# A change to a kernel

A Trainium2 kernel in raw Bass. Each change is traced through the code before it is run; then its result is given, and at the end why.

## The inputs

The reference program's inputs, by name, type and shape:

~~~text
L0_attn_a_x: float32 [16, 256, 128]
L0_attn_a_Wq: float32 [128, 128]
L0_attn_a_bq: float32 [128]
L0_attn_a_Wk: float32 [128, 128]
L0_attn_a_bk: float32 [128]
L0_attn_a_Wv: float32 [128, 128]
L0_attn_a_bv: float32 [128]
L0_attn_a_W1: float32 [128, 128]
L0_attn_a_b1: float32 [128]
L0_attn_a_W2: float32 [512, 128]
L0_attn_a_b2: float32 [512]
L0_attn_a_W3: float32 [128, 512]
L0_attn_a_b3: float32 [128]
L0_attn_b_Wq: float32 [128, 128]
L0_attn_b_bq: float32 [128]
L0_attn_b_Wk: float32 [2, 128, 128]
L0_attn_b_bk: float32 [2, 128]
L0_attn_b_Wv: float32 [2, 128, 128]
L0_attn_b_bv: float32 [2, 128]
L0_attn_b_Wo: float32 [128, 128]
L0_attn_b_bo: float32 [128]
L0_attn_b_ln_g: float32 [128]
L0_attn_b_ln_b: float32 [128]
L0_ffn_router_w: float32 [8, 128]
L0_ffn_w1: float32 [8, 512, 128]
L0_ffn_w2: float32 [8, 128, 512]
L1_attn_a_in_proj_w: float32 [512, 128]
L1_attn_a_conv_w: float32 [256, 1, 4]
L1_attn_a_x_proj_w: float32 [96, 256]
L1_attn_a_dt_proj_w: float32 [256, 64]
L1_attn_a_dt_proj_b: float32 [256]
L1_attn_a_A_log: float32 [256, 16]
L1_attn_a_D: float32 [256]
L1_attn_a_out_proj_w: float32 [128, 256]
L1_attn_b_W_qkv: float32 [128, 384]
L1_attn_b_W_proj: float32 [128, 128]
L1_attn_b_b_proj: float32 [128]
L1_attn_b_lambda_q1: float32 [4]
L1_attn_b_lambda_k1: float32 [4]
L1_attn_b_lambda_q2: float32 [4]
L1_attn_b_lambda_k2: float32 [4]
L1_attn_b_subln_w: float32 [8]
L1_ffn_Wg: float32 [128, 8]
L1_ffn_W1: float32 [8, 128, 256]
L1_ffn_W2: float32 [8, 256, 128]
L2_attn_a_W_in: float32 [512, 128]
L2_attn_a_W_x: float32 [34, 256]
L2_attn_a_W_dt: float32 [256, 1]
L2_attn_a_b_dt: float32 [256]
L2_attn_a_A_log: float32 [256, 16]
L2_attn_a_B_bias: float32 [16]
L2_attn_a_C_bias: float32 [16]
L2_attn_a_B_norm_w: float32 [16]
L2_attn_a_C_norm_w: float32 [16]
L2_attn_a_rope_freqs: float32 [8]
L2_attn_a_D: float32 [256]
L2_attn_a_W_out: float32 [128, 256]
L2_attn_b_W_Q: float32 [128, 1024]
L2_attn_b_W_K: float32 [128, 1024]
L2_attn_b_W_V: float32 [128, 1024]
L2_attn_b_gn_weight: float32 [128]
L2_attn_b_gn_bias: float32 [128]
L2_ffn_signatures_raw: float32 [64, 128]
L2_ffn_knot_values: float32 [8]
L2_ffn_temperature: float32 [1]
L2_ffn_compress_w1: float32 [128, 32]
L2_ffn_compress_b1: float32 [32]
L2_ffn_compress_w2: float32 [32, 2]
L2_ffn_compress_b2: float32 [2]
L2_ffn_spline_w1: float32 [64, 2, 16]
L2_ffn_spline_b1: float32 [64, 16]
L2_ffn_spline_w2: float32 [64, 16, 1]
L2_ffn_spline_b2: float32 [64, 1]
L2_ffn_directions: float32 [64, 128]
L2_ffn_norm_gamma: float32 [128]
L2_ffn_norm_beta: float32 [128]
L2_ffn_output_scale: float32 [1]
L3_attn_a_q_w: float32 [128, 128]
L3_attn_a_kv_w: float32 [16, 128]
L3_attn_a_proj_w: float32 [128, 128]
L3_attn_a_proj_b: float32 [128]
L3_attn_b_Wq: float32 [128, 128]
L3_attn_b_bq: float32 [128]
L3_attn_b_Wk: float32 [128, 128]
L3_attn_b_bk: float32 [128]
L3_attn_b_Wv: float32 [128, 128]
L3_attn_b_bv: float32 [128]
L3_attn_b_Wo: float32 [128, 128]
L3_attn_b_bo: float32 [128]
L3_attn_b_g1: float32 [128]
L3_attn_b_be1: float32 [128]
L3_attn_b_W1: float32 [128, 512]
L3_attn_b_b1: float32 [512]
L3_attn_b_W2: float32 [512, 128]
L3_attn_b_b2: float32 [128]
L3_attn_b_g2: float32 [128]
L3_attn_b_be2: float32 [128]
L3_ffn_router_w: float32 [8, 128]
L3_ffn_router_b: float32 [8]
L3_ffn_w1: float32 [8, 1024, 128]
L3_ffn_b1: float32 [8, 1024]
L3_ffn_w2: float32 [8, 128, 512]
L3_ffn_b2: float32 [8, 128]
~~~

## The kernel

This version passes the check below. Parts that the changes do not touch are left out, as marked.

~~~python
from contextlib import ExitStack
import numpy as np
import concourse.bass as bass
from concourse import mybir
F32 = mybir.dt.float32
BF16 = mybir.dt.bfloat16
U32 = mybir.dt.uint32
I32 = mybir.dt.int32
ALU = mybir.AluOpType
ACT = mybir.ActivationFunctionType
AX = mybir.AxisListType
P = 128
BATCH, SEQ, D = 16, 256, 128
# ... lines 14 to 18 left out
BPG = GROUP // SEQ
# ... lines 20 to 38 left out
    def sem(self, name):
        self.sems.append(self.stack.enter_context(self.nc.semaphore(f"{self.name}_{name}")))
        return self.sems[-1]
    def clear(self):
        for sem in self.sems:
# ... lines 44 to 60 left out
def load_first(nc, k):
    NT, NC = 64, 8
    NS = NC + NT
    PART = TILES // 4
    with Scope(nc, "load") as s:
# ... lines 66 to 70 left out
        def _(sp):
# ... lines 72 to 75 left out
            sp.dma_start(k.ident[:], k.dram["c_ident"]).then_inc(ident_loaded, 16)
# ... lines 77 to 338 left out
def softmax8(nc, k, name, top2_first, bias=None):
    with Scope(nc, name) as s:
# ... lines 341 to 343 left out
        top = s.sb("top", [P, TILES])
# ... lines 345 to 351 left out
        def _(dve):
# ... lines 353 to 360 left out
            nc.vector.tensor_tensor(shifted[:], logits, per_tile(top[:]), ALU.subtract).then_inc(shift_ready, 1)
# ... lines 362 to 380 left out
def sparse_experts(nc, k, name, consts, choices, up_chunks, chunks, gated=False):
    HT = TILES // 2
    per_group = 10 if choices == 2 else 12
    NH = -(-(choices * HT + 7) // per_group) * per_group
    NT, NG = 2 * NH, 2 * NH // per_group
    UP = up_chunks * P
    before, carry, carry8, steps, tile_no = (consts[f"c_{n}"] for n in ("before", "carry16", "carry8", "steps", "tile_no"))
    with Scope(nc, name) as s:
        mask, incl, pos = s.sb("mask", [P, 2, 8, HT]), s.sb("incl", [P, 2, 8, HT]), s.sb("pos", [P, 2, 8, HT])
        reach, tiles, ends, base = s.sb("reach", [P, 16, HT]), s.sb("tiles", [P, 16]), s.sb("ends", [P, 16]), s.sb("base", [P, 16])
# ... lines 391 to 419 left out
        landed = [[s.sem(f"landed{i}{part}") for part in range(2)] for i in range(2)]
# ... lines 421 to 428 left out
        def since(engine, sem, count):
            if count > 0:
                engine.wait_ge(sem, count)
# ... lines 432 to 575 left out
        def _(pool):
# ... lines 577 to 589 left out
            for n in range(2 * choices * HT):
                h = n // (choices * HT)
                if n % (choices * HT) == 0:
                    for i in range(2):
                        pool.wait_ge(kept[i], 16 * (NG // 2 // 2) * (h + 1))
# ... lines 595 to 598 left out
        def _(sp):
# ... lines 600 to 602 left out
            def load(g):
# ... lines 604 to 607 left out
                for part in range(2):
                    some = slice(part * half, (part + 1) * half)
                    sp.dma_start(xin[g % 2][:, some, :], rows(k.slots_x, g)[:, some, :]).then_inc(landed[g % 2][part], 16)
# ... lines 611 to 618 left out
        def _(pe):
# ... lines 620 to 637 left out
            def turn(j):
                g, i = divmod(j, per_group)
                part, rest = divmod(i, per_group // 2)
                if rest == 0:
                    pe.wait_ge(landed[g % 2][part], 16 * (g // 2 + 1))
                since(pe, xt_ready, j - 1)
                nc.tensor.transpose(turned[j % 2][:], xin[g % 2][:, i, :], k.ident[:]).then_inc(turned_up, 1)
# ... lines 645 to 672 left out
def sorted_experts(nc, k, name, consts, up_chunks, chunks, gated=False):
    NT = 2 * TILES + 7
    PAIRS, SPAN = 2 * TILES, 8
    RING, LAG = 12, 10
# ... lines 677 to 679 left out
    before, carry, steps, tile_no, pair_no, lane, tile_start, spare = (consts[f"c_{n}"] for n in (
        "before", "not_first_tile", "steps32", "tile_no71", "pair_no", "lane", "tile_start", "spare_row"))
    spare_lane, own_no = consts["c_spare_lane"], consts["c_own_no"]
    with Scope(nc, name) as s:
        incl, pos, reach = (s.sb(n, [P, 8, TILES]) for n in ("incl", "pos", "reach"))
        mask = s.sb("mask", [P, 8, TILES], BF16)
        tiles, ends, base = s.sb("tiles", [P, 8]), s.sb("ends", [P, 8]), s.sb("base", [P, 8])
# ... lines 687 to 699 left out
        both = [buf.rearrange("p (t c d) -> p t c d", c=2, d=D) for buf in (flat(k.XN[:]), k.XNT[:])]
# ... lines 701 to 730 left out
        def since(engine, sem, count):
            if count > 0:
                engine.wait_ge(sem, count)
# ... lines 734 to 860 left out
        def _(act):
            def scale(g):
                act.wait_ge(hot, g + 1)
                nc.scalar.activation(in_tile[g % 4][:, 0].rearrange("p h j l -> p (h j l)"), raw[g % 4].rearrange("p h j l -> p (h j l)"),
                                     ACT.Copy, scale=own_no[:, 0:1]).then_inc(scaled, 1)
# ... lines 866 to 879 left out
            nc.scalar.copy(before16[:], before[:]).then_inc(cast, 1)
# ... lines 881 to 963 left out
        def _(pe):
# ... lines 965 to 994 left out
            def turn(j):
                pe.wait_ge(gathered[j % RING], 16 * (moved[j % RING] + j // RING + 1))
                since(pe, xt_ready, j - 1)
                nc.tensor.transpose(turned[j % 2], xin[j % RING], k.ident[:]).then_inc(turned_up, 1)
# ... lines 999 to 1053 left out
def claim_by_capacity(nc, k, name):
    cap = TOKENS // 8
    BITS = 30
    with Scope(nc, name) as s:
        before, carry, weight = s.sb("before", [P, P]), s.sb("carry", [P, 8 * TILES]), s.sb("weight", [P, 8, TILES])
# ... lines 1059 to 1079 left out
        def _(sp):
            sp.dma_start(same[:], k.dram["c_same_expert"]).then_inc(loaded, 16)
            sp.dma_start(before[:], k.dram["c_before"]).then_inc(loaded, 16)
# ... lines 1083 to 1153 left out
        def _(pe):
# ... lines 1155 to 1162 left out
            nc.tensor.transpose(floors_ps[:], lines[:], k.ident[0:8, 0:8]).then_inc(floored, 1)
# ... lines 1164 to 1184 left out
def l0_attn_a(nc, k, name):
    PAIRS = BATCH // 2
    with Scope(nc, name) as s:
# ... lines 1188 to 1214 left out
        def since(engine, sem, count):
            if not isinstance(count, int) or count > 0:
                engine.wait_ge(sem, count)
# ... lines 1218 to 1221 left out
        def _(pe):
# ... lines 1223 to 1239 left out
            def mix(u, m):
                since(pe, mixed, u - m)
                pe.wait_ge(exped, u + 1)
                for kt in range(TPB):
                    nc.tensor.matmul(den_ps[m], k.ones[:], e[m][:, kt, :], start=(kt == 0), stop=(kt == TPB - 1))
                for kt in range(TPB):
                    last = nc.tensor.matmul(o_ps[m], qkv[m][:, kt, 2 * D:3 * D], e[m][:, kt, :], start=(kt == 0), stop=(kt == TPB - 1))
                last.then_inc(summed, 1)
# ... lines 1248 to 1338 left out
        def _(dve):
# ... lines 1340 to 1347 left out
            def scale(u, m):
# ... lines 1349 to 1384 left out
def l0_attn_b(nc, k, name):
    QK = 3 * D
    HD = 8
    PAIRS = BATCH // 2
    with Scope(nc, name) as s:
# ... lines 1390 to 1412 left out
        turned_o, ont_ready, y_ready, done = s.sem("turned_o"), s.sem("ont_ready"), s.sem("y_ready"), s.sem("done")
# ... lines 1414 to 1421 left out
        def since(engine, sem, count):
            if not isinstance(count, int) or count > 0:
                engine.wait_ge(sem, count)
# ... lines 1425 to 1437 left out
        def _(pe):
# ... lines 1439 to 1446 left out
            def take_from_state(u, m):
                pe.wait_ge(done, u + 1)
# ... lines 1449 to 1494 left out
        def _(act):
# ... lines 1496 to 1509 left out
            def keep_out(u, m):
                act.wait_ge(turned_o, u + 1)
                nc.scalar.activation(ont[m][:], turned_o_ps[m], ACT.Identity, bias=w["L0b_be"][:], scale=w["L0b_g"][:]).then_inc(ont_ready, 1)
# ... lines 1513 to 1531 left out
            act.sem_inc(done, 2)
# ... lines 1533 to 1536 left out
        def _(dve):
# ... lines 1538 to 1547 left out
            def scale(u, m):
# ... lines 1549 to 1571 left out
            def add_out(u, m):
# ... lines 1573 to 1575 left out
                nc.vector.tensor_tensor(x, x, o_ps[m], ALU.add).then_inc(done, 1)
# ... lines 1577 to 1603 left out
def l3_attn_b(nc, k, name):
    HD, CH = 8, 4
    PAIRS = BATCH // 2
    with Scope(nc, name) as s:
# ... lines 1608 to 1639 left out
        def since(engine, sem, count):
            if not isinstance(count, int) or count > 0:
                engine.wait_ge(sem, count)
# ... lines 1643 to 1652 left out
        def _(pe):
# ... lines 1654 to 1659 left out
            def first_out(u, m):
# ... lines 1661 to 1665 left out
                for t in range(TPB):
                    last = nc.tensor.matmul(y_ps[m][:, t, :], ctxt[m][:, t * P:(t + 1) * P], w["L3b_wo"][:], start=False, stop=True,
                                            skip_group_check=True)
# ... lines 1669 to 1731 left out
        def _(act):
# ... lines 1733 to 1748 left out
            def keep_rows(u, m):
                act.wait_ge(turned_a, u + 1)
                nc.scalar.activation(at[m][:], turned_a_ps[m], ACT.Identity, bias=w["L3b_be1"][:], scale=w["L3b_g1"][:]).then_inc(at_ready, 1)
# ... lines 1752 to 1783 left out
        def _(dve):
# ... lines 1785 to 1800 left out
            def scale(u, m):
# ... lines 1802 to 1854 left out
def l3_attn_a(nc, k, name):
    H, HD, WIN = 16, 8, 32
    WPT, WPG = P // WIN, SEQ // WIN
    HB = P // WIN
    AH = 8
    with Scope(nc, name) as s:
# ... lines 1861 to 1868 left out
        p, top, den = s.two("p", [P, TPB * H, WIN]), s.sb("top", [P, TPB * H]), s.two("den", [P, TPB * H])
        pt, o, ot = s.sb("pt", [P, TPB, H // HB, P]), s.sb("o", [P, TPB * H, HD]), s.sb("ot", [P, SEQ])
# ... lines 1871 to 1875 left out
        turned_o, ot_ready, y_up, added = s.sem("turned_o"), s.sem("ot_ready"), s.sem("y_up"), s.sem("added")
# ... lines 1877 to 1888 left out
        def since(engine, sem, count):
            if not isinstance(count, int) or count > 0:
                engine.wait_ge(sem, count)
        @block.tensor
        def _(pe):
# ... lines 1894 to 1906 left out
            def project_out(u):
                since(pe, added, u)
                nc.tensor.matmul(y_ps[:, 0:SEQ], k.ones_row[0:1, 0:P], w["L3a_bo"][:], start=True, stop=False, skip_group_check=True)
                pe.wait_ge(ot_ready, u + 1)
                for t in range(TPB):
                    last = nc.tensor.matmul(y_ps[:, t * D:(t + 1) * D], ot[:, t * P:(t + 1) * P], w["L3a_wo"][:], start=False, stop=True,
                                            skip_group_check=True)
# ... lines 1914 to 1925 left out
            def mix(u, m):
                pe.wait_ge(vals_ready, u + 1)
                since(pe, o_ready, u)
                pe.wait_ge(pt_ready, u + 1)
                for t in range(TPB):
                    for c in range(H // HB):
                        for i in range(WPT):
                            last = nc.tensor.matmul(o_ps[i * WIN:(i + 1) * WIN, 0, t * D + c * HB * HD:t * D + (c + 1) * HB * HD],
                                                    pt[:, t, c, i * WIN:(i + 1) * WIN], vals[m][:, t * WPT + i, :], start=True, stop=True)
                last.then_inc(o_up, 1)
# ... lines 1936 to 1976 left out
        def _(act):
# ... lines 1978 to 1987 left out
            def step(i, par):
# ... lines 1989 to 1995 left out
                if has(i + 1):
                    act.wait_ge(shifted, i + 2)
                    nc.scalar.activation(p[1 - par][:], p[1 - par][:], ACT.Exp, scale=HD ** -0.5).then_inc(exped, 1)
                if has(i):
                    act.wait_ge(turned_o, i + 1)
                    nc.scalar.copy(ot[:], o_ps[:, 1, :]).then_inc(ot_ready, 1)
# ... lines 2002 to 2005 left out
        def _(dve):
# ... lines 2007 to 2012 left out
            def shift(u, m):
# ... lines 2014 to 2017 left out
                nc.vector.tensor_tensor(p[m][:], scores, per_row(top[:], WIN), ALU.subtract).then_inc(shifted, 1)
# ... lines 2019 to 2053 left out
class StateScan:
    def __init__(self, nc, k, s, delta, dx, a, b_spare=()):
# ... lines 2056 to 2069 left out
        self.part_ready, self.remains_ready = s.sem("part_ready"), s.sem("remains_ready")
# ... lines 2071 to 2086 left out
    def sp_rows(self, sp, g, bc_ready, low=None):
# ... lines 2088 to 2117 left out
    def act_state(self, act, g, par, n, first):
        for i in range(CHH):
            if 2 * n + i > 2 or not first:
                act.wait_ge(self.h_ready, g * (2 * NST) + (2 * n + i - 2))
            self.nc.scalar.activation(self.da_half(g, n, i)[:, :, 1:], self.delta[par][:, i, :].rearrange("p (b t) -> p b t", b=BPG)[:, :, 1:],
                                      ACT.Exp, scale=self.a[:, i * NST + n:i * NST + n + 1]).then_inc(self.da_ready, 1)
# ... lines 2124 to 2141 left out
    def pool_split(self, pool, par, piece):
        nc = self.nc
        part, remains = divmod(piece, 2)
        source, rows = self.rest[32 * part:32 * part + 32, 0:GROUP - END], self.parts[par][32 * part:32 * part + 32, 0:GROUP - END]
        pool.drain()
        if remains:
            nc.gpsimd.tensor_tensor(self.rest[32 * part + 32:32 * part + 64, 0:GROUP - END], source, rows, ALU.subtract)
        else:
            copy = nc.gpsimd.tensor_copy(rows, source)
            if part == 2:
                copy.then_inc(self.split_ready, 1)
        pool.drain()
    def act_parts(self, act, q):
        par = q % 2
        for part in range(3):
            rows = slice(32 * part, 32 * part + 32)
            if part > 0:
                act.wait_ge(self.remains_ready, 2 * (q - 1) + part)
            copy = self.nc.scalar.copy(self.parts[par][rows, 0:GROUP - END], self.rest[rows, 0:GROUP - END])
            copy.then_inc(self.part_ready if part < 2 else self.split_ready, 1)
    def pool_remains(self, pool, q, part):
        rows = slice(32 * part, 32 * part + 32)
        pool.wait_ge(self.part_ready, 2 * (q - 1) + part + 1)
        if part == 1:
            pool.wait_ge(self.split_ready, q)
        pool.drain()
        self.nc.gpsimd.tensor_tensor(self.rest[32 * part + 32:32 * part + 64, 0:GROUP - END], self.rest[rows, 0:GROUP - END],
                                     self.parts[q % 2][rows, 0:GROUP - END], ALU.subtract).then_inc(self.remains_ready, 1)
        pool.drain()
    def dve_split(self, dve, par):
        for part in range(3):
            source, rows = self.rest[32 * part:32 * part + 32, 0:GROUP - END], self.parts[par][32 * part:32 * part + 32, 0:GROUP - END]
            dve.drain()
            copy = self.nc.vector.tensor_copy(rows, source)
            if part == 2:
                copy.then_inc(self.split_ready, 1)
            else:
                dve.drain()
                self.nc.vector.tensor_tensor(self.rest[32 * part + 32:32 * part + 64, 0:GROUP - END], source, rows, ALU.subtract)
# ... lines 2181 to 2190 left out
    def dve_state(self, dve, g, par, n, first):
# ... lines 2192 to 2200 left out
        elif g + 1 < GROUPS:
# ... lines 2202 to 2209 left out
def l1_attn_a(nc, k, name):
    R, TAPS = 64, 4
    with Scope(nc, name) as s:
# ... lines 2213 to 2234 left out
        def since(engine, sem, count):
            if count > 0:
                engine.wait_ge(sem, count)
# ... lines 2238 to 2240 left out
        def _(pe):
# ... lines 2242 to 2272 left out
            def project_out(q):
                pe.wait_ge(scan.y_ready, q + 1)
                for i in range(CHH):
                    for t in range(GT):
                        last = nc.tensor.matmul(aux[:, 1, t * P:(t + 1) * P], y[:, i, t * P:(t + 1) * P], w["L1a_wout"][:, i * D:(i + 1) * D],
                                                start=(i == 0 and t == 0), stop=(i == 1), skip_group_check=True)
# ... lines 2279 to 2364 left out
        def _(act):
# ... lines 2366 to 2396 left out
            def log_term(q):
                nc.scalar.activation(soft[:], soft[:], ACT.Exp, scale=-1.0)
# ... lines 2399 to 2443 left out
        def _(dve):
# ... lines 2445 to 2462 left out
            for i in range(CHH):
                for j in range(TAPS):
                    nc.vector.tensor_scalar(taps[:, i, j, :], k.ident[:], w["L1a_conv"][:, i * TAPS + j:i * TAPS + j + 1], None, ALU.mult)
                last = nc.vector.tensor_scalar(direct[:, i, :], k.ident[:], w["L1a_d"][:, i:i + 1], None, ALU.mult)
# ... lines 2467 to 2488 left out
def l2_attn_a(nc, k, name):
# ... lines 2490 to 2496 left out
    with Scope(nc, name) as s:
# ... lines 2498 to 2535 left out
        def since(engine, sem, count):
            if count > 0:
                engine.wait_ge(sem, count)
        @block.tensor
        def _(pe):
# ... lines 2541 to 2597 left out
            def project_out(q):
                pe.wait_ge(scan.y_ready, q + 1)
                pe.wait_ge(root_ready, min(q + 3, GROUPS))
                for i in range(CHH):
                    for t in range(GT):
                        last = nc.tensor.matmul(aux[:, 1, t * P:(t + 1) * P], y[:, i, t * P:(t + 1) * P], w["L2a_wout"][:, i * D:(i + 1) * D],
                                                start=(i == 0 and t == 0), stop=(i == 1), skip_group_check=True)
# ... lines 2605 to 2708 left out
        def _(act):
# ... lines 2710 to 2718 left out
            def count_turns(q):
# ... lines 2720 to 2722 left out
                nc.scalar.activation(ang[:], cum[:], ACT.Identity, bias=w["c_phase"][:], scale=freq[:])
                act.drain()
                nc.scalar.activation(turns[:], ang[:], ACT.Identity, bias=round_up[:], scale=1.0 / TURN)
# ... lines 2726 to 2729 left out
            def weigh(q):
                since(act, lam_up, q)
                nc.scalar.activation(lam[LAM:F, :].rearrange("p (b t) -> p b t", b=BPG)[:, :, 1:],
                                     ssm[LAM:F, :].rearrange("p (b t) -> p b t", b=BPG)[:, :, 1:], ACT.Tanh, scale=0.5).then_inc(lam_ready, 1)
# ... lines 2734 to 2756 left out
            def log_term(q):
                nc.scalar.activation(size, size, ACT.Exp, scale=-1.0)
                act.drain()
                nc.scalar.activation(size, size, ACT.Ln, bias=1.0).then_inc(soft_ready, 1)
            def root(q):
# ... lines 2762 to 2765 left out
                nc.scalar.activation(rinv[:], rinv[:], ACT.Exp, scale=-0.5).then_inc(root_ready, 1)
# ... lines 2767 to 2841 left out
        def _(dve):
# ... lines 2843 to 2907 left out
            for i in range(CHH):
                nc.vector.tensor_scalar(direct[:, i, :], k.ident[:], w["L2a_d"][:, i:i + 1], None, ALU.mult)
            nc.vector.tensor_scalar(minus[:], k.ident[:], -1.0, None, ALU.mult).then_inc(diag_ready, 1)
# ... lines 2911 to 2957 left out
def l2_attn_b(nc, k, name):
    H, ROT = 8, 64
# ... lines 2960 to 2962 left out
    UNITS = 2 * BPG
    AW = P + SEQ
    GN = D // 16
    with Scope(nc, name) as s:
# ... lines 2967 to 2987 left out
        def since(engine, sem, count):
            if count > 0:
                engine.wait_ge(sem, count)
        @block.tensor
        def _(pe):
# ... lines 2993 to 3011 left out
            def score(n, r):
                u = n * UNITS + r
# ... lines 3014 to 3020 left out
            def mix(n, r):
                g, p = divmod(n, PAIRS)
                u = n * UNITS + r
                i, b = divmod(r, BPG)
                h = 2 * p + i
                pe.wait_ge(a_ready, u + 1)
                if p == 0 and r == 0:
                    pe.wait_ge(v_ready, (g + 1) * 2 * GT)
                    since(pe, o_read, g)
                for col, row_tile, key_tile in ((0, 0, 0), (P, 1, 0), (2 * P, 1, 1)):
                    last = nc.tensor.matmul(o_ps[:, b * TPB + key_tile, :], a[u % 4][:, col:col + P],
                                            v[g % 2][:, b * TPB + row_tile, h * D:(h + 1) * D],
                                            start=(h == 0 and b == 0 and col == 0), stop=(h == H - 1), skip_group_check=True)
                last.then_inc(mixed, 1)
# ... lines 3035 to 3042 left out
            for n in range(ALL):
# ... lines 3044 to 3052 left out
                mix(n, 0)
# ... lines 3054 to 3056 left out
                mix(n, 1)
# ... lines 3058 to 3060 left out
                mix(n, 2)
                if more:
                    project_v(g + 1, 2 * p + 1)
                mix(n, 3)
        @block.scalar
        def _(act):
            def keep_passed(n, i):
                act.wait_ge(pass_up, n + 1)
                since(act, a_up, (n - 1) * UNITS)
# ... lines 3070 to 3075 left out
            def keep_v(g, j):
                t, half = divmod(j, 2)
                act.wait_ge(v_up, g * 2 * GT + j + 1)
                since(act, mixed, (g - 1) * PAIRS * UNITS)
# ... lines 3080 to 3110 left out
        def _(dve):
# ... lines 3112 to 3127 left out
            def decay(n, r):
                u = n * UNITS + r
# ... lines 3130 to 3132 left out
            def centre(g):
                dve.wait_ge(mixed, (g + 1) * PAIRS * UNITS)
# ... lines 3135 to 3147 left out
            def scale(g):
# ... lines 3149 to 3166 left out
            for n in range(ALL):
# ... lines 3168 to 3182 left out
                if g > 0:
                    if p == 0:
                        spread_of(g - 1)
                    if p == 2:
                        scale(g - 1)
# ... lines 3188 to 3191 left out
            scale(GROUPS - 1)
            add_out(GROUPS - 1)
def l2_ffn(nc, k, name):
    NT, NC, KN = 64, 8, 8
    NS = NC + NT
    PER = NT // NC
# ... lines 3198 to 3200 left out
    UNITS = GROUP // SEQ
    with Scope(nc, name) as s:
# ... lines 3203 to 3213 left out
        top, cluster, member = s.sb("top", [P, TILES]), s.sb("cluster", [P, TILES, NC]), s.sb("member", [P, TILES, PER])
# ... lines 3215 to 3218 left out
        pt = s.two("pt", [P, UNITS * P])
        sp, mag = s.two("sp", [P, GT, 2, G2]), s.two("mag", [P, GT])
# ... lines 3221 to 3235 left out
        def since(engine, sem, count):
            if count > 0:
                engine.wait_ge(sem, count)
        @block.tensor
        def _(pe):
# ... lines 3241 to 3248 left out
            def turn(g):
# ... lines 3250 to 3252 left out
                for u in range(UNITS):
                    first = g * GT + u * TPB
                    last = nc.tensor.transpose(turned[g % 2][:, u * P:(u + 1) * P], k.PICK[:, first:first + TPB, :].rearrange("p t n -> p (t n)"), k.ident[:])
                last.then_inc(turned_up, 1)
            def fetch_rows(g):
                pe.wait_ge(pt_ready, g + 1)
                since(pe, rows_used, g - 1)
                for u in range(UNITS):
# ... lines 3261 to 3280 left out
        def _(act):
            def calibrate(came, first):
                nc.scalar.activation(at[:], came, ACT.Sigmoid, scale=temp[:])
# ... lines 3284 to 3286 left out
                for j in range(KN - 1):
                    nc.scalar.activation(over[j][:], at[:], ACT.Relu, scale=float(KN - 1), bias=w["c_minus_knot"][:, j:j + 1]).then_inc(over_ready, 1)
# ... lines 3289 to 3301 left out
            def keep_turned(g):
                act.wait_ge(turned_up, g + 1)
                since(act, rows_up, g - 1)
                nc.scalar.copy(pt[g % 2][:], turned[g % 2][:, 0:UNITS * P]).then_inc(pt_ready, 1)
            def centre(g):
                act.wait_ge(shift_ready, g + 1)
                for t in range(GT):
                    last = nc.scalar.activation(unit[g % 2][:, t, :], y[g % 2][:, t, :], ACT.Identity, scale=rstd[g % 2][:, t:t + 1], bias=shift[g % 2][:, t:t + 1])
# ... lines 3310 to 3343 left out
        def _(dve):
# ... lines 3345 to 3348 left out
            def calibrate(done):
                for j in range(KN - 1):
                    dve.wait_ge(over_ready, done + j + 1)
# ... lines 3352 to 3357 left out
            def first_largest(out):
                nc.vector.tensor_reduce(top[:], gates[:], AX.X, ALU.max)
                dve.drain()
                nc.vector.tensor_tensor(out[:], gates[:], per_tile(top[:], PER), ALU.is_equal)
# ... lines 3362 to 3364 left out
                nc.vector.tensor_reduce(top[:], out[:], AX.X, ALU.max)
                dve.drain()
                nc.vector.tensor_tensor(out[:], out[:], per_tile(top[:], PER), ALU.is_equal)
# ... lines 3368 to 3453 left out
def l1_attn_b(nc, k, name):
    H, HD, VD, VC = 16, 4, 8, 32
    UNITS, RING, ROWS, NG = 2 * BATCH, 4, 36, 4
# ... lines 3457 to 3461 left out
    with Scope(nc, name) as s:
        names = [("L1b_wqk", [P, 2 * D]), ("L1b_wv", [P, D]), ("L1b_wo", [P, D]), ("L1b_bo", [1, TPB * D]), ("L1b_lam", [P, 4 * HD]),
# ... lines 3464 to 3470 left out
        hi, mid, lo = [[spare[3 * c + part].bitcast(BF16) for c in range(16)] for part in range(3)]
# ... lines 3472 to 3476 left out
        top = [s.sb(f"top{i}", [P, TPB, 2, H // 2]) for i in range(2)]
        t_neg, (t_hi, t_mid, t_lo) = s.sb("t_neg", [H, SEQ]), [s.sb(f"t_{n}", [H, SEQ], BF16) for n in ("hi", "mid", "lo")]
# ... lines 3479 to 3483 left out
        ot = s.sb("ot", [P, SEQ])
        m_ps = [s.ps(f"m_ps{i}", [P, TPB, SEQ]) for i in range(3)]
        s_ps = [s.ps(f"s_ps{i}", [P, TPB, SEQ]) for i in range(3)]
        o_ps, misc = s.ps("o_ps", [P, TPB, SEQ]), s.ps("misc", [P, TPB, SEQ])
        exped, consts_ready, ones_ready, ones_in = s.sem("exped"), s.sem("consts_ready"), s.sem("ones_ready"), s.sem("ones_in")
        proj_up, hi_ready, rest_ready, lo_ready = (s.sem(n) for n in ("proj_up", "hi_ready", "rest_ready", "lo_ready"))
        v_up, v_kept, vx_ready = s.sem("v_up"), s.sem("v_kept"), s.sem("vx_ready")
        stored = [s.sem(f"stored{i}") for i in range(GROUPS)]
# ... lines 3492 to 3498 stand in the diff
        PREP = [(g, x) for g in range(GROUPS) for x in range(2)]
        def since(engine, sem, count):
            if not isinstance(count, int) or count > 0:
                engine.wait_ge(sem, count)
        def after(turn, n, units):
            return turn + (n + units) // RING, (n + units) % RING
        def exists(turn, n):
            return not isinstance(turn, int) or 0 <= turn * RING + n < UNITS
        def over_units(engine, step):
            for n in range(RING):
                step(0, n)
            with engine.Fori(1, UNITS // RING - 1) as turn:
                for n in range(RING):
                    step(turn, n)
            for n in range(RING):
                step(UNITS // RING - 1, n)
        @block.sync
        def _(sp):
            def store_parts(c):
# ... lines 3518 to 3520 left out
                for part, tiles in enumerate((hi, mid, lo)):
                    first, apart = ((part * 12, 4), (part * 4, 12))[x]
                    for r in range(3):
                        row = first + r * apart
                        dst = stacked[x][row:row + 4, :, g * GROUP:(g + 1) * GROUP].rearrange("d j t -> j d t")
                        sp.dma_start(dst, tiles[c]).then_inc(stored[g], 16)
            def load(u):
                b, i = divmod(u, 2)
                for rows, buf in zip(stacked, (qr[u % RING], kr[u % RING])):
                    for par in range(2):
# ... lines 3531 to 3538 stand in the diff
            sp.wait_ge(ones_ready, 1)
            for buf in kr:
                for r in (FIRST_TOP, 64 + FIRST_TOP):
# ... lines 3542 to 3552 left out
            for u in range(UNITS):
                if u + 3 < UNITS:
# ... lines 3555 to 3558 left out
                if u + 1 < UNITS:
# ... lines 3560 to 3563 left out
        def _(pe):
            pe.wait_ge(loaded, 16 * len(names))
            for c, (g, x) in enumerate(PREP):
# ... lines 3567 to 3601 left out
            def mix(turn, n, c, t):
                u = turn * RING + n
                if t == 0:
                    pe.wait_ge(e_ready, u * H + (4 * c + 4))
                    since(pe, mixed_ready, u * NG + c)
                    if c == 0:
                        pe.wait_ge(vx_ready, turn * 2 + (n // 2 + 1))
                for h in range(4 * c, 4 * c + 4):
                    r = h % 4 * VC
                    last = nc.tensor.matmul(o_ps[r:r + VC, 0, :], vx[n // 2][:, t, h, :], e[h][:, t, :], start=(t == 0), stop=(t == TPB - 1))
                if t == TPB - 1:
                    last.then_inc(o_up, 1)
            def turn_mixed(turn, n, c):
                pe.wait_ge(mixed_ready, (turn * RING + n) * NG + (c + 1))
                for t in range(TPB):
                    last = nc.tensor.transpose(misc[:, 0, t * P:(t + 1) * P], mixed[c % 2][:, t * P:(t + 1) * P], k.ident[:])
                last.then_inc(turned, 1)
# ... lines 3619 to 3636 stand in the diff
                u, b = turn * RING + n, turn * 2 + n // 2
# ... lines 3638 to 3684 stand in the diff
                max_maps(0, 1, m)
                if m == 2:
                    turn_tops(0, 0)
            pe.wait_ge(t_neg_ready, 1)
            over_units(pe, step)
            end = UNITS // RING - 1, RING - 1
            pe.wait_ge(num_ready, UNITS * NG - 2)
            turn_mixed(*end, 2)
            for t in range(TPB):
# ... lines 3694 to 3700 stand in the diff
            turn_o(BATCH - 1)
            project_o(BATCH - 1)
        @block.scalar
        def _(act):
            act.wait_ge(consts_ready, 1)
            nc.scalar.activation(lam[:], lam[:], ACT.Exp).then_inc(exped, 1)
            for c, (g, x) in enumerate(PREP):
                act.wait_ge(proj_up, c + 1)
                nc.scalar.copy(hi[c], flat(m_ps[c % 3][:])).then_inc(hi_ready, 1)
                if x == 1:
                    act.wait_ge(v_up, g + 1)
# ... lines 3712 to 3718 stand in the diff
            def keep_num(turn, n, c):
                act.wait_ge(turned, (turn * RING + n) * NG + (c + 1))
                nc.scalar.copy(num[n // 2][:, n % 2, :, 4 * c:4 * c + 4, :],
# ... lines 3722 to 3728 stand in the diff
                for h in range(H):
                    if h % 4 == 0:
# ... lines 3731 to 3760 stand in the diff
            keep_o(BATCH - 2)
            keep_o(BATCH - 1)
        @block.gpsimd
        def _(pool):
# ... lines 3765 to 3769 left out
                nc.gpsimd.tensor_tensor(lo[c], rest[c % 2], mid[c], ALU.subtract).then_inc(lo_ready, 1)
            def spread_v(b, par):
                nc.gpsimd.tensor_copy(vx[par][:, :, :, 0:VD], v[:, bass.ds(b * TPB, TPB), :].rearrange("p t (h d) -> p t h d", d=VD)).then_inc(vx_ready, 1)
            def split_tops(turn, n):
# ... lines 3774 to 3784 stand in the diff
                heads = num[par][:].rearrange("p i t h d -> p (i t h) d")
                since(pool, o_turned, b)
                pool.wait_ge(rden_ready, b + 1)
                nc.gpsimd.tensor_tensor(att[:].rearrange("p i n d -> p (i n) d"), heads[:, :, 0:VD], per_row(rden[:], VD), ALU.mult)
# ... lines 3789 to 3806 left out
            def step(turn, n):
                u, b = turn * RING + n, turn * 2 + n // 2
                if exists(*after(turn, n, 1)):
                    split_tops(*after(turn, n, 1))
                if n % 2 == 0:
                    if exists(*after(turn, n, 2)):
                        since(pool, o_up, u * NG)
                        pool.wait_ge(v_kept, GROUPS)
                        spread_v(b + 1, 1 - n // 2)
                    if exists(*after(turn, n, -2)):
                        subtract_maps(b - 1, 1 - n // 2)
                elif exists(*after(turn, n, -3)):
# ... lines 3819 to 3823 left out
        def _(dve):
# ... lines 3825 to 3849 left out
            def keep_max(turn, n, h):
                dve.wait_ge(m_up, (turn * RING + n) * H + (h + 1))
                nc.vector.tensor_reduce(top[n % 2][:, :, h % 2, h // 2], m_ps[BANK[n * H + h]][:], AX.X, ALU.max).then_inc(max_ready, 1)
            def invert(b, par, groups):
                dve.wait_ge(num_ready, groups)
                nc.vector.reciprocal(rden[:], num[par][:].rearrange("p i t h d -> p (i t h) d")[:, :, VD]).then_inc(rden_ready, 1)
            def mean_square(b):
                dve.wait_ge(sq_ready, b + 1)
                nc.vector.tensor_reduce(ms[:], sq, AX.X, ALU.add)
                dve.drain()
                nc.vector.tensor_scalar(ms[:], ms[:], 1.0 / VD, 1e-5, ALU.mult, ALU.add).then_inc(ms_ready, 1)
# ... lines 3861 to 3867 stand in the diff
                two_on = after(turn, n, 2)
                for h in range(H):
                    if exists(*two_on):
                        keep_max(*two_on, h)
                    if h == 9 and n % 2 == 0 and exists(*after(turn, n, -2)):
                        invert(b - 1, 1 - n // 2, u * NG)
                    if h == 15 and n % 2 == 0 and exists(*after(turn, n, -2)):
                        mean_square(b - 1)
                    if h == 13 and n % 2 == 0 and exists(*after(turn, n, -4)):
                        add_out(b - 2)
            for h in range(H):
                keep_max(0, 0, h)
            for h in range(H):
                keep_max(0, 1, h)
            over_units(dve, step)
            invert(BATCH - 1, 1, UNITS * NG)
# ... lines 3884 to 3889 left out
def layouts(inp):
# ... lines 3891 to 3954 left out
    both = lambda n: np.concatenate([a[f"L2_attn_a_{c}_{n}"][even_odd] for c in "BC"]).reshape(32, 1)
# ... lines 3956 to 3991 left out
    o["L1b_wo"], o["L1b_bo"] = a["L1_attn_b_W_proj"], np.tile(a["L1_attn_b_b_proj"], TPB).reshape(1, TPB * D)
# ... lines 3993 to 4019 left out
def build(nc, dram, out, plan):
    k = Core(nc, dram)
    with k.stack:
# ... lines 4023 to 4029 left out
        k.ones_row = k.keep("ones_row", [1, GROUP])
# ... lines 4031 to 4034 left out
        k.ident = k.keep("c_ident", [P, P])
# ... lines 4036 to 4059 left out
        for n, step in enumerate(plan):
# ... lines 4061 to 4081 left out
~~~

## The check

Each version is built for the chip and then run in the instruction-level simulator with its race detector on. The run must end, and the outputs must be finite and agree with the reference within bounds. A version can fail by a data race, a semaphore race, a deadlock, NaN or inf, wrong values, a read of memory that it has not written, or a refusal by the build. The simulator fills memory that was never written with NaN and refuses most reads of bytes that still belong to an earlier tile.

## Change 1, to the kernel above

~~~diff
--- before.py
+++ after.py
@@ -3492,7 +3492,8 @@
         landed = [s.sem(f"landed{i}") for i in range(RING)]
         tops_in = [s.sem(f"tops_in{i}") for i in range(2)]
         m_up, max_ready, s_up, e_ready = s.sem("m_up"), s.sem("max_ready"), s.sem("s_up"), s.sem("e_ready")
-        tops_up, t_neg_ready, t_lo_ready = s.sem("tops_up"), s.sem("t_neg_ready"), s.sem("t_lo_ready")
+        tops_up, t_neg_ready = s.sem("tops_up"), s.sem("t_neg_ready")
+        t_hi_ready, t_mid_ready, t_lo_ready = s.sem("t_hi_ready"), s.sem("t_mid_ready"), s.sem("t_lo_ready")
         o_up, mixed_ready, turned, num_ready = s.sem("o_up"), s.sem("mixed_ready"), s.sem("turned"), s.sem("num_ready")
         rden_ready, sq_ready, ms_ready, o_ready, o_turned, ot_ready, y_up, done = (s.sem(n) for n in ("rden_ready", "sq_ready", "ms_ready", "o_ready", "o_turned", "ot_ready", "y_up", "done"))
         block = s.block()
@@ -3531,8 +3532,8 @@
                         src = rows[:, i * H + par:(i + 1) * H:2, b * SEQ:(b + 1) * SEQ]
                         sp.dma_start(buf[par * 64:par * 64 + ROWS, :, :], src).then_inc(landed[u % RING], 16)
             def insert_tops(u):
-                sp.wait_ge(t_lo_ready, u + 1)
-                for part, tiles in enumerate((t_hi, t_mid, t_lo)):
+                for part, (tiles, part_ready) in enumerate(((t_hi, t_hi_ready), (t_mid, t_mid_ready), (t_lo, t_lo_ready))):
+                    sp.wait_ge(part_ready, u + 1)
                     for par in range(2):
                         row = par * 64 + FIRST_TOP + part
                         sp.dma_start(qr[u % RING][row:row + 1, :, :], tiles[par * 8:par * 8 + 8, :]).then_inc(tops_in[u % 2], 16)
@@ -3619,18 +3620,18 @@
             def turn_tops(turn, n):
                 pe.wait_ge(max_ready, (turn * RING + n) * H + H)
                 for t in range(TPB):
-                    last = nc.tensor.transpose(misc[0:H, 0, t * P:(t + 1) * P], top[n % 2][:, t, :, :].rearrange("p i m -> p (i m)"), k.ident[:])
+                    last = nc.tensor.transpose(misc[0:H, 1, t * P:(t + 1) * P], top[n % 2][:, t, :, :].rearrange("p i m -> p (i m)"), k.ident[:])
                 last.then_inc(tops_up, 1)
             def turn_o(b):
                 pe.wait_ge(o_ready, b + 1)
                 for t in range(TPB):
-                    last = nc.tensor.transpose(misc[:, 0, t * P:(t + 1) * P], o[:, t * H:(t + 1) * H, :].rearrange("p h d -> p (h d)"), k.ident[:])
+                    last = nc.tensor.transpose(misc[:, 1, t * P:(t + 1) * P], o[:, t * H:(t + 1) * H, :].rearrange("p h d -> p (h d)"), k.ident[:])
                 last.then_inc(o_turned, 1)
             def project_o(b):
                 pe.wait_ge(ot_ready, b + 1)
-                nc.tensor.matmul(misc[:, 0, :], k.ones_row[0:1, 0:P], w["L1b_bo"][:], start=True, stop=False, skip_group_check=True)
+                nc.tensor.matmul(misc[:, 1, :], k.ones_row[0:1, 0:P], w["L1b_bo"][:], start=True, stop=False, skip_group_check=True)
                 for t in range(TPB):
-                    last = nc.tensor.matmul(misc[:, 0, t * D:(t + 1) * D], ot[:, t * P:(t + 1) * P], w["L1b_wo"][:], start=False, stop=True,
+                    last = nc.tensor.matmul(misc[:, 1, t * D:(t + 1) * D], ot[:, t * P:(t + 1) * P], w["L1b_wo"][:], start=False, stop=True,
                                             skip_group_check=True)
                 last.then_inc(y_up, 1)
             def step(turn, n):
@@ -3638,47 +3639,28 @@
                 before, one_on, two_on = after(turn, n, -1), after(turn, n, 1), after(turn, n, 2)
                 finishing = n % 2 == 0 and exists(*after(turn, n, -4))
                 for m in range(H // 2):
+                    mixing = (*before, 3) if m < 2 else (turn, n, m // 2 - 1)
+                    mixed_last = (*before, 2 + m // 2) if m < 4 else (turn, n, m // 2 - 2)
                     score_maps(turn, n, m)
-                    mixing = (*before, 3) if m == 1 else (turn, n, m // 2 - 1) if m % 2 == 1 else None
-                    if mixing is not None and exists(*mixing[0:2]):
-                        mix(*mixing, 0)
+                    if m % 2 == 1 and exists(*mixing[0:2]):
+                        mix(*mixing, 1)
                     if exists(*two_on):
                         max_maps(*two_on, m)
-                    if mixing is not None and exists(*mixing[0:2]):
-                        mix(*mixing, 1)
-                    if m == 1 and exists(*before):
-                        pe.wait_ge(num_ready, u * NG - 2)
-                        turn_mixed(*before, 2)
-                    if m == 2 and exists(*one_on):
-                        since(pe, num_ready, u * NG - 1)
+                    if m % 2 == 0 and exists(*mixed_last[0:2]):
+                        since(pe, num_ready, u * NG + (m // 2 - 2))
+                        turn_mixed(*mixed_last)
+                    if m % 2 == 0 and exists(*mixing[0:2]):
+                        mix(*mixing, 0)
+                    if m == 1 and exists(*one_on):
+                        if n % 2 == 1 and exists(*after(turn, n, -5)):
+                            pe.wait_ge(done, b - 1)
+                        pe.wait_ge(t_neg_ready, u + 1)
                         turn_tops(*one_on)
-                    if m == 3:
-                        if exists(*before):
-                            if exists(*one_on):
-                                pe.wait_ge(t_neg_ready, u + 2)
-                            else:
-                                pe.wait_ge(num_ready, u * NG - 1)
-                            turn_mixed(*before, 3)
-                    if m == 4 and finishing:
-                        pe.wait_ge(num_ready, u * NG)
+                    if m == 3 and finishing:
+                        pe.wait_ge(t_neg_ready, u + 2)
                         turn_o(b - 2)
-                    if m == 5:
-                        if finishing:
-                            pe.wait_ge(ot_ready, b - 1)
-                        elif exists(*before):
-                            pe.wait_ge(num_ready, u * NG)
-                        else:
-                            pe.wait_ge(t_neg_ready, 2)
-                        turn_mixed(turn, n, 0)
-                    if m == 6 and finishing:
-                        pe.wait_ge(num_ready, u * NG + 1)
+                    if m == 5 and finishing:
                         project_o(b - 2)
-                    if m == 7:
-                        if finishing:
-                            pe.wait_ge(done, b - 1)
-                        else:
-                            pe.wait_ge(num_ready, u * NG + 1)
-                        turn_mixed(turn, n, 1)
             for m in range(H // 2):
                 max_maps(0, 0, m)
             for m in range(H // 2):
@@ -3694,7 +3676,6 @@
                 mix(*end, 3, t)
             pe.wait_ge(num_ready, UNITS * NG - 1)
             turn_mixed(*end, 3)
-            pe.wait_ge(num_ready, UNITS * NG)
             turn_o(BATCH - 2)
             project_o(BATCH - 2)
             pe.wait_ge(done, BATCH - 1)
@@ -3712,7 +3693,7 @@
                     nc.scalar.copy(v[:, g * GT:(g + 1) * GT, :].rearrange("p t d -> p (t d)"), flat(s_ps[g % 3][:])).then_inc(v_kept, 1)
             def split_tops(turn, n):
                 act.wait_ge(tops_up, turn * RING + (n + 1))
-                nc.scalar.activation(t_neg[:], misc[0:H, 0, :], ACT.Copy, scale=-1.0).then_inc(t_neg_ready, 1)
+                nc.scalar.activation(t_neg[:], misc[0:H, 1, :], ACT.Copy, scale=-1.0).then_inc(t_neg_ready, 1)
             def keep_mixed(turn, n, c):
                 act.wait_ge(o_up, (turn * RING + n) * NG + (c + 1))
                 nc.scalar.copy(mixed[c % 2][:], o_ps[:, 0, :]).then_inc(mixed_ready, 1)
@@ -3722,7 +3703,7 @@
                                misc[:, 0, :].rearrange("p (t h d) -> p t h d", t=TPB, h=4)[:, :, :, 0:VD + 1]).then_inc(num_ready, 1)
             def keep_o(b):
                 act.wait_ge(o_turned, b + 1)
-                nc.scalar.copy(ot[:], misc[:, 0, :]).then_inc(ot_ready, 1)
+                nc.scalar.copy(ot[:], misc[:, 1, :]).then_inc(ot_ready, 1)
             def step(turn, n):
                 u, b = turn * RING + n, turn * 2 + n // 2
                 before, one_on = after(turn, n, -1), after(turn, n, 1)
@@ -3731,30 +3712,29 @@
                         since(act, o_up, u * NG + (h // 4 - 3))
                     act.wait_ge(s_up, u * H + (h + 1))
                     nc.scalar.activation(e[h][:], s_ps[BANK[n * H + h]][:], ACT.Exp, scale=HD ** -0.5).then_inc(e_ready, 1)
-                    if h == 0 and exists(*before):
-                        keep_mixed(*before, 2)
+                    if h == 1 and exists(*before):
+                        keep_num(*before, 2)
                     if h == 3 and exists(*before):
-                        keep_num(*before, 2)
-                    if h == 4 and exists(*before):
                         keep_mixed(*before, 3)
-                    if h == 5 and exists(*one_on):
+                    if h == 4 and exists(*one_on):
                         split_tops(*one_on)
-                    if h == 7 and exists(*before):
+                    if h == 5 and exists(*before):
                         keep_num(*before, 3)
                     if h == 7:
                         keep_mixed(turn, n, 0)
                     if h == 8 and n % 2 == 0 and exists(*after(turn, n, -4)):
                         keep_o(b - 2)
+                    if h == 9:
+                        keep_num(turn, n, 0)
                     if h == 11:
-                        keep_num(turn, n, 0)
-                    if h == 12:
                         keep_mixed(turn, n, 1)
+                    if h == 13:
+                        keep_num(turn, n, 1)
                     if h == 15:
-                        keep_num(turn, n, 1)
+                        keep_mixed(turn, n, 2)
             split_tops(0, 0)
             over_units(act, step)
             end = UNITS // RING - 1, RING - 1
-            keep_mixed(*end, 2)
             keep_num(*end, 2)
             keep_mixed(*end, 3)
             keep_num(*end, 3)
@@ -3774,11 +3754,11 @@
                 pool.wait_ge(t_neg_ready, turn * RING + (n + 1))
                 halves = lambda buf: buf.rearrange("h (t q) -> h t q", t=TPB)
                 once = k.ones[0:H, :].rearrange("h (t q) -> h t q", t=1).to_broadcast([H, TPB, P])
-                nc.gpsimd.tensor_tensor(halves(t_hi[:]), halves(t_neg[:]), once, ALU.mult)
+                nc.gpsimd.tensor_tensor(halves(t_hi[:]), halves(t_neg[:]), once, ALU.mult).then_inc(t_hi_ready, 1)
                 pool.drain()
                 nc.gpsimd.tensor_tensor(t_neg[:], t_neg[:], t_hi[:], ALU.subtract)
                 pool.drain()
-                nc.gpsimd.tensor_tensor(halves(t_mid[:]), halves(t_neg[:]), once, ALU.mult)
+                nc.gpsimd.tensor_tensor(halves(t_mid[:]), halves(t_neg[:]), once, ALU.mult).then_inc(t_mid_ready, 1)
                 pool.drain()
                 nc.gpsimd.tensor_tensor(t_lo[:], t_neg[:], t_mid[:], ALU.subtract).then_inc(t_lo_ready, 1)
             def subtract_maps(b, par):
@@ -3861,7 +3841,7 @@
             def add_out(b):
                 dve.wait_ge(y_up, b + 1)
                 x = k.X[:, bass.ds(b * TPB, TPB), :]
-                nc.vector.tensor_tensor(x, x, misc[:, 0, :].rearrange("p (t d) -> p t d", d=D), ALU.add).then_inc(done, 1)
+                nc.vector.tensor_tensor(x, x, misc[:, 1, :].rearrange("p (t d) -> p t d", d=D), ALU.add).then_inc(done, 1)
                 take_stats(nc, dve, k, b * TPB, TPB)
             def step(turn, n):
                 u, b = turn * RING + n, turn * 2 + n // 2
~~~

### Trace

**Step 1. The hunks in order (all in `l1_attn_b`).**
- Semaphores: `t_hi_ready` and `t_mid_ready` are new.
- SP `insert_tops`: one wait per part replaces a single wait on `t_lo_ready`.
- PE `turn_tops`, `turn_o`, `project_o`: their output moves from `misc[:, 0]` to `misc[:, 1]`. `turn_mixed` stays in `misc[:, 0]`.
- PE `step`: `turn_mixed` goes to even m, `mix` t=0 to even m and t=1 to odd m, `turn_tops` to m=1, `turn_o` to m=3, `project_o` to m=5. Many waits go.
- PE tail: the wait `num_ready, UNITS * NG` before `turn_o(BATCH - 2)` goes.
- ACT: `split_tops` and `keep_o` read `misc[:, 1]`. The order in `step` changes, and `keep_mixed(.., 2)` moves to h=15.
- Pool: two increments are added.
- DVE: `add_out` reads `misc[:, 1]`.

**Step 2. The split of the tops.** Pool writes `t_hi`, then `t_mid`, then `t_lo`, each with its own increment, and SP waits for `u + 1` on each. Could Pool overwrite `t_hi` for u+1 while a DMA still reads it? Pool waits for `t_neg_ready`, which ACT raises at h=4 of unit u, after Exp on scores of unit u. Those scores take the inserted rows; the wait on `tops_in` in `score_maps` is left out, but the change does not touch it. Pool's later instructions only read `t_hi` and `t_mid`, as the DMAs do. The new increments are consistent.

**Step 3. Bytes of `misc[:, 0]`.** The writers are `turn_mixed` with waits 4u-2 (group 2 of u-1), 4u-1 (group 3), 4u (group 0) and 4u+1 (group 1). At u=5 these are 18, 19, 20, 21. `keep_num` raises `num_ready` to 18 at h=13 of unit 4, to 19 at h=1 of unit 5, to 20 at h=5 and to 21 at h=9. Each write follows the read of its predecessor. At u=0 only groups 0 and 1 run, with `since` 0 and 1.

**Step 4. Bytes of `misc[:, 1]`.** `turn_tops` at u waits for `t_neg_ready >= u + 1`, the read of the previous tops. At odd u from 5 it also waits for `done >= b - 1`: at u=5, `done >= 1`, which `add_out(0)` gives in unit 4. `turn_o` waits for `t_neg_ready >= u + 2`, and `project_o` for `ot_ready`. In the tail, u=31 has no `one_on`, so no `done` wait precedes `turn_o(14)`. Is `add_out(13)` finished? DVE runs it at h=13 of unit 30, before `mean_square(14)` at h=15, which holds a `dve.drain()` before `ms_ready`. `turn_o(14)` waits for `o_ready >= 15`; the lines between `ms_ready` and `o_ready` are left out, but the normalisation needs that mean square. The bytes look ordered.

**Step 5. Deadlock, middle trip u=5.** PE m=0 needs `num_ready` 18 and `mixed_ready` 19, both from ACT's unit 4. ACT h=1 needs `turned` 19, given at PE m=0. h=3 needs `o_up` 20, from m=1; h=4 needs `tops_up`, from m=1. PE m=2 needs `mixed_ready` 20 (h=3), and score 3 was issued at m=1. PE m=4 needs `num_ready` 20 (h=5) and `mixed_ready` 21 (h=7); head 7 was issued at m=3. m=6 needs 21 (h=9) and `mixed_ready` 22 (h=11); head 11 was issued at m=5, and so was `o_up` 22. h=15 needs `o_up` 23 from m=7. No cycle appears. In the tail, ACT's `keep_num(2)`, `keep_mixed(3)`, `keep_num(3)` match the PE order.

**Step 6. `mixed`, `o_ps`, `num`, `top`.** `keep_mixed(u, 2)` at h=15 rewrites `mixed[0]` after `keep_num(u, 0)` at h=9 has seen its transpose. `keep_mixed(3)` at h=3 follows `keep_num(1)` of the prior unit at h=13. `mix` group c waits for `mixed_ready` 4u+c, so `o_ps` has been read. `num[n // 2]` is now rewritten at h=9, still behind `keep_o(b - 2)` at h=8, which requires the finished output of the old batch. `top[n % 2]` is rewritten only behind a later `max_maps`, and matmuls complete in program order. These hold.

**Step 7. The bank of `misc`.** Shape `[P, TPB, SEQ]` is 2 × 256 × 4 = 2048 bytes per partition, so both halves fill exactly one bank, assuming it starts on one. The Trainium skill's PSUM page says that two different engines touching one bank in one 32-partition quadrant collide even at disjoint columns; the guard must be per bank. Are the halves ordered against each other?
- At u=5, m=0: `turn_mixed(*before, 2)` writes half 0. ACT's `keep_num(*before, 2)` reads it at h=1.
- At m=1: PE passes `score_maps(1)`, `mix(.., 3, 1)` and `max_maps`, then waits for `done` 1, `t_neg_ready` 6 and `max_ready`, and writes half 1 on partitions 0 to 15.

None of these waits comes from `keep_num(*before, 2)`. `t_neg_ready` 6 was raised in ACT's unit 4. With three score banks, head 3 needs at most Exp of head 0, which precedes that read. `mixed_ready` 19 is also from unit 4. Before the change, `since(pe, num_ready, u * NG - 1)` stood in front of `turn_tops`. Nothing printed replaces it.

**Step 8. The other crossings.** `turn_o` at m=3 waits for h=4's `t_neg_ready`, while `keep_num(*before, 3)` at h=5 reads half 0. `turn_mixed(turn, n, 1)` at m=6 waits for `num_ready` 4u+1 and `mixed_ready` 4u+2 only, while DVE's `add_out` at h=13 reads half 1 after `y_up`; the old wait on `done` at m=7 is gone. `add_out` becomes ready after heads 12 and 13 of `max_maps`, which PE issues right before that transpose. In the tail, `turn_o(14)` is no longer behind `keep_num(*end, 3)`. Four pairs are thus unordered within one bank, all 128 partitions being involved in three of them.

**Step 9. Written bits.** `project_o` starts with `start=True` over half 1 and clears the whole bank's bits. Half 0 holds only finished transposes, and no transpose stands between its three matmuls. The values stay right.

**Step 10. Weighing.** By bytes and semaphore counts the schedule is sound. By bank it is not: the removed `num_ready` and `done` waits kept PE writes off `misc` while ACT or DVE read it. The earliest pair is `turn_tops` at m=1 against `keep_num(*before, 2)`, first met at u=1. The forecast is a PSUM bank conflict, a race; the doubt is whether the detector goes by bank or only by bytes.

Verdict before the run: it fails with a data race (chance of passing: 30 in 100).

### Result

The version failed with a data race.

~~~text
PsumBankConflict: PSUM bank conflict (core 0): PE WRITE(s6_l1_attn_b_misc) and the earlier Activation READ(s6_l1_attn_b_misc) both use PSUM bank 7, partitions 0-31, and nothing orders them: the earlier instruction is Activation instruction #1460 and engine PE is only synchronized with Activation instructions through #1458.
Prior Instruction I-26609 : ACT TensorCopy wait:S[s6_l1_attn_b_turned]>=3 out=[dt.float32@s6_l1_attn_b_num0_set+72:[[576, 128], [144, 2], [1, 36]]] in=[dt.float32@s6_l1_attn_b_misc_set:[[512, 128], [32, 8], [1, 9]]]  update:S[s6_l1_attn_b_num_ready]++1
Current Instruction I-24739 :  PE Matmult wait:S[s6_l1_attn_b_max_ready]>=48 out=[dt.float32@s6_l1_attn_b_misc_set+256:[[512, 16], [1, 128]]] in=[dt.float32@c_ident_set:[[128, 128], [1, 128]], dt.float32@s6_l1_attn_b_top0_set:[[32, 128], [1, 16]]] start_tensor_calc=True stop_tensor_calc=True is_transpose=True tile_size=(128, 32) tile_position=(0, 0) 
~~~

## Trying a fix

Step 7 found this pair. `turned>=3` marks `keep_num` of unit 0, group 2, Activation #1460; `max_ready>=48` marks `turn_tops` for unit 2, issued at u=1. PE knows Activation only through #1458. Step 8 names the same slip elsewhere, so every crossing is mended.

~~~diff
--- before.py
+++ after.py
@@ -3647,4 +3647,10 @@
                     if exists(*two_on):
                         max_maps(*two_on, m)
+                    if m == 2 and exists(*one_on):
+                        pe.wait_ge(t_neg_ready, u + 2)
+                    if m == 4 and finishing:
+                        pe.wait_ge(ot_ready, b - 1)
+                    if m == 6 and finishing:
+                        pe.wait_ge(done, b - 1)
                     if m % 2 == 0 and exists(*mixed_last[0:2]):
                         since(pe, num_ready, u * NG + (m // 2 - 2))
@@ -3656,9 +3662,11 @@
                             pe.wait_ge(done, b - 1)
                         pe.wait_ge(t_neg_ready, u + 1)
+                        since(pe, num_ready, u * NG - 1)
                         turn_tops(*one_on)
                     if m == 3 and finishing:
-                        pe.wait_ge(t_neg_ready, u + 2)
+                        pe.wait_ge(num_ready, u * NG)
                         turn_o(b - 2)
                     if m == 5 and finishing:
+                        pe.wait_ge(num_ready, u * NG + 1)
                         project_o(b - 2)
             for m in range(H // 2):
@@ -3677,4 +3685,5 @@
             pe.wait_ge(num_ready, UNITS * NG - 1)
             turn_mixed(*end, 3)
+            pe.wait_ge(num_ready, UNITS * NG)
             turn_o(BATCH - 2)
             project_o(BATCH - 2)
~~~

Each PE write to `misc` now follows the read of the preceding write, in either half. The risk is deadlock. Yet h=4 needs scores from m=2, h=8 those from m=4, and `add_out` at h=13 needs maps from m=6; all are issued before the new waits. At u=0 the wait at m=2 also protects group 0. A fault in left-out lines, or one that the conflict hid, remains possible but less likely than a pass. Chance of passing: 86 in 100.

The patched version passed the check.

The pass confirms the waits as a set; no hunk was tested alone, and the patched version was not run on a chip. The patch cures the fault. It gives up the overlap that the second half seemed to allow: no PE write to one half now runs while the other is read. The kept m=1 waits on `done` and on `t_neg_ready, u + 1` ask for counts that earlier waits already cover. The moved outputs, per-part insertion and new order stay.

## Why change 1 failed

The rule that decides is the one step 7 takes from the Trainium skill's PSUM page: order by bank and quadrant, whatever the columns. Before the change, `since(pe, num_ready, u * NG - 1)` stood before `turn_tops`, and `num_ready`, `t_neg_ready`, `ot_ready` and `done` waits stood before the other PE writes.

A chip would be at risk too (not run). The same page says a TensorE write overlapping a ScalarE read in one bank and quadrant raises `PSUM_COLLISION` and mostly returns wrong read data.

The trace in hindsight. Step 7 decided it: bank size, the missing `num_ready` wait and the exact pair, with u=1 named in step 10.

Step 8 is false in "Four pairs are thus unordered". At least seven are. It missed `turn_mixed(*before, 3)` at m=2 against `split_tops` at h=4 (its latest wait is met at h=3), `turn_mixed(turn, n, 0)` at m=4 against `keep_o` at h=8 (met at h=7), and `project_o` at m=5 against `keep_num(turn, n, 0)` at h=9 (met at h=8). The patched version has a wait for all seven, the tail's `turn_o(14)` included.

The result settles step 10's doubt: the detector goes by bank. Steps 2, 4 and 7 leaned in part on left-out lines, among them `score_maps` and `BANK`. The three pairs added here also assume that no wait in the left-out `score_maps` or `max_maps` orders them; the message reports only the pair of step 7.

To carry over. When PSUM users are moved to another slice of a tile or their waits are thinned, compute whether both slices lie in one bank, and order every pair of different engines per bank and quadrant, not per byte.
